# A change to a kernel

A Trainium2 kernel in Tile for eight cores. Each change is traced through the code before it is run; then its result is given, and at the end why.

## The inputs

From the reference program:

~~~python
kernel_name = 'mk_conv_preact_d2_conv_nchw256_r4_8675ad'
~~~

The reference program's inputs, by name, type and shape, before any split over the cores:

~~~text
x: bfloat16 [32, 64, 56, 56]
L0_conv_weight: bfloat16 [64, 64, 3, 3]
L0_conv_scale: bfloat16 [64]
L1_conv_v_reduce: bfloat16 [16, 64]
L1_conv_g_reduce: bfloat16 [16]
L1_conv_b_reduce: bfloat16 [16]
L1_conv_bn_gamma: bfloat16 [16]
L1_conv_bn_beta: bfloat16 [16]
L1_conv_bn_mean: bfloat16 [16]
L1_conv_bn_var: bfloat16 [16]
L1_conv_v_span: bfloat16 [784, 16]
L1_conv_g_span: bfloat16 [784]
L1_conv_b_span: bfloat16 [784]
~~~

## The kernel

This version passes the check below.

~~~python
import contextlib
import numpy as np
import ml_dtypes
from concourse import bass, mybir
from concourse.libnrt import PhysicalAddress, logical_to_physical_core_id, get_dma_mask_from_physical
BF = mybir.dt.bfloat16
F32 = mybir.dt.float32
AF = mybir.ActivationFunctionType
OP = mybir.AluOpType
E = mybir.EngineType
NP = 119
NQ = 117
NPC = 19
CHUNKS = [(0, 0, 1), (0, 1, 2), (0, 3, 3), (0, 6, 2), (1, 0, 3), (1, 3, 3), (1, 6, 1), (1, 7, 1)]
MAXR = 3
EPS = 1e-5
def input_shard_spec():
    return {"x": (("core_a", "core_b", "hbm"), None, None, None)}
def kernel(tc, ins, outs):
    nc = tc.nc
    out = outs[0]
    x = ins["x"]
    ident_d = nc.inline_tensor(np.eye(128, dtype=np.float32).astype(ml_dtypes.bfloat16), name="c_ident")
    pa = np.zeros((128, 128), np.float32)
    pb = np.zeros((128, 2, 128), np.float32)
    for i in range(128):
        for j in range(128):
            if i // 2 == j // 2:
                pa[i, j] = 0.5
            if (i % 64) // 2 == (j % 64) // 2:
                pb[i, j // 64, j] = 0.25
    pair_d = nc.inline_tensor(np.concatenate([pa, pb.reshape(128, 256)], axis=1), name="c_pair")
    e17 = np.zeros((17, NP), np.float32)
    mk = np.zeros((NP, 7), np.float32)
    for f in range(7):
        for j in range(17):
            e17[j, f * 17 + j] = 1.0
            mk[f * 17 + j, 6 - f] = 1.0
    e17_d = nc.inline_tensor(e17, name="c_e17")
    mk_d = nc.inline_tensor(mk, name="c_mask")
    Wp = nc.dram_tensor("wp_tab", [11, 16, 19 * 17], BF)
    Xd = [nc.dram_tensor(f"xpatch{P}", [3, 1241, 128], BF) for P in range(2)]
    recv = [nc.dram_tensor(f"recv{k}", [7, 128, 392 * n], BF) for k, (P, r0, n) in enumerate(CHUNKS)]
    with contextlib.ExitStack() as st:
        cpool = st.enter_context(tc.tile_pool(name="const", bufs=1))
        xpool = st.enter_context(tc.tile_pool(name="xp", bufs=1))
        wk = st.enter_context(tc.tile_pool(name="wk", bufs=2))
        xtp = st.enter_context(tc.tile_pool(name="xt", bufs=2))
        up = st.enter_context(tc.tile_pool(name="u", bufs=3))
        ps8 = st.enter_context(tc.psum_pool(name="ps8", bufs=1))
        rot = [0, 0]
        def banks2():
            j = (rot[0] + 1) // 2 % 3
            rot[0] = 2 * ((rot[0] + 1) // 2) + 2
            return ps8.tile([128, 2, 512], F32, name=f"pair{j}", offset=4096 * j)
        def bank_of6(dt=F32):
            j = rot[0] % 6
            rot[0] += 1
            return ps8.tile([128, 2048 // mybir.dt.size(dt)], dt, name=f"one{j}_{mybir.dt.size(dt)}", offset=2048 * j)
        def bank_small():
            j = 6 + rot[1] % 2
            rot[1] += 1
            return ps8.tile([128, 512], F32, name=f"small{j}", offset=2048 * j)
        xin = [xpool.tile([128, 56, 56], BF, name=f"xin{P}") for P in range(2)]
        def load_x(P):
            for h in range(2):
                nc.sync.dma_start(out=xin[P][:, 28 * h:28 * h + 28, :].rearrange("p h w -> p (h w)"),
                                  in_=x[2 * P:2 * P + 2, :, 28 * h:28 * h + 28, :].rearrange("b c h w -> (b c) (h w)"))
        load_x(0)
        csc = cpool.tile([64, 1], BF, name="csc")
        nc.scalar.dma_start(out=csc[:], in_=ins["L0_conv_scale"][:].rearrange("(p o) -> p o", o=1))
        ident = cpool.tile([128, 128], BF, name="ident")
        nc.scalar.dma_start(out=ident[:], in_=ident_d[:])
        cw = cpool.tile([64, 64, 9], BF, name="cw")
        nc.scalar.dma_start(out=cw[:], in_=ins["L0_conv_weight"][:].rearrange("o i kh kw -> o i (kh kw)"))
        pair = cpool.tile([128, 384], F32, name="pair")
        nc.scalar.dma_start(out=pair[:, :128], in_=pair_d[:, :128])
        epst = cpool.tile([128, 2], F32, name="epst")
        nc.vector.memset(epst[:, 0:1], EPS)
        nc.scalar.activation(out=epst[:, 1:2], in_=epst[:, 0:1], func=AF.Sqrt)
        vs = cpool.tile([112, 7, 16], BF, name="vs")
        load_x(1)
        nc.sync.dma_start(out=vs[:], in_=ins["L1_conv_v_span"][:].rearrange("(ki q) j -> q ki j", ki=7))
        gs = cpool.tile([112, 7], BF, name="gs")
        nc.sync.dma_start(out=gs[:], in_=ins["L1_conv_g_span"][:].rearrange("(ki q) -> q ki", ki=7), allow_slow_non_contiguous=True)
        bs = cpool.tile([112, 7], BF, name="bs")
        nc.sync.dma_start(out=bs[:], in_=ins["L1_conv_b_span"][:].rearrange("(ki q) -> q ki", ki=7), allow_slow_non_contiguous=True)
        vr = cpool.tile([16, 64], BF, name="vr")
        nc.sync.dma_start(out=vr[:], in_=ins["L1_conv_v_reduce"][:])
        sm = cpool.tile([16, 6], BF, name="sm")
        for i, n in enumerate(("g_reduce", "b_reduce", "bn_gamma", "bn_beta", "bn_mean", "bn_var")):
            nc.sync.dma_start(out=sm[:, i:i + 1], in_=ins["L1_conv_" + n][:].rearrange("(p o) -> p o", o=1))
        e17t = cpool.tile([17, NP], F32, name="e17t")
        nc.sync.dma_start(out=e17t[:], in_=e17_d[:])
        mask = cpool.tile([NP, 7], F32, name="mask")
        nc.sync.dma_start(out=mask[:], in_=mk_d[:])
        nc.sync.dma_start(out=pair[:, 128:], in_=pair_d[:, 128:])
        xs = [[xpool.tile([128, 30, 58], BF, name=f"xs{P}{h}") for h in range(2)] for P in range(2)]
        x1f = [xpool.tile([128, 3600], BF, name=f"x1n{P}") for P in range(2)]
        x1n = [t[:, :3360].rearrange("p (h w) -> p h w", w=60) for t in x1f]
        x1 = [xpool.tile([128, 56, 56], BF, name=f"x1_{P}") for P in range(2)]
        for P in range(2):
            for h in range(2):
                nc.gpsimd.memset(xs[P][h][:, 29 * h:29 * h + 1, :], 0.0)
                nc.gpsimd.memset(xs[P][h][:, :, 0:58:57], 0.0)
        zt = cpool.tile([128, 384], BF, name="zt")
        nc.gpsimd.memset(zt[:], 0.0)
        for P in range(2):
            nc.gpsimd.memset(x1n[P][:, :, 56:60], 0.0)
            nc.gpsimd.memset(x1f[P][:, 3360:], 0.0)
        zv = zt[:].rearrange("p (w c) -> p w c", w=3)
        nc.gpsimd.dma_start(out=Wp[0:2].rearrange("k g f -> (k g) f"), in_=zt[:32, :323])
        nc.gpsimd.dma_start(out=Wp[9:11].rearrange("k g f -> (k g) f"), in_=zt[:32, :323])
        for P in range(2):
            nc.gpsimd.dma_start(out=Xd[P][:, 0:61, :].rearrange("w r c -> r w c"), in_=zv[:61])
            nc.gpsimd.dma_start(out=Xd[P][:, 1181:1241, :].rearrange("w r c -> r w c"), in_=zv[:60])
        sgw = cpool.tile([64, 9, 2, 64], BF, name="sgw")
        dsc = cpool.tile([64, 64], BF, name="dsc")
        wc = cpool.tile([128, 9, 64], BF, name="wc")
        def conv_weights_a():
            for h in range(2):
                nc.scalar.activation(out=sgw[:, :, h, :], in_=cw[:].rearrange("o i k -> o k i"), func=AF.Sign)
            nc.vector.tensor_tensor(out=dsc[:], in0=ident[:64, :64], in1=csc[:, 0:1].to_broadcast([64, 64]), op=OP.mult)
        def conv_weights_b():
            ptw = banks2()
            for k in range(9):
                nc.tensor.matmul(ptw[:, k // 8, (k % 8) * 64:(k % 8) * 64 + 64], lhsT=sgw[:, k, :, :].rearrange("o h i -> o (h i)"),
                                 rhs=dsc[:], start=True, stop=True)
            nc.vector.tensor_copy(out=wc[:].rearrange("p k o -> p (k o)"), in_=ptw[:].rearrange("p a b -> p (a b)")[:, :576])
        R = {}
        load = [0.0, 0.0]
        sums = [cpool.tile([128, 2], F32, name=f"sums{P}") for P in range(2)]
        negm = [cpool.tile([128, 1], F32, name=f"negm{P}") for P in range(2)]
        def mean(P):
            for h in range(2):
                nc.vector.tensor_scalar(out=x1[P][:, 28 * h:28 * h + 28, :], in0=xin[P][:, 28 * h:28 * h + 28, :], scalar1=1.0, scalar2=0.0,
                                        op0=OP.mult, op1=OP.add, accum_out=sums[P][:, h:h + 1])
        def mean_pair(P):
            pm = bank_small()
            for h in range(2):
                nc.tensor.matmul(pm[:, :1], lhsT=pair[:, 0:128], rhs=sums[P][:, h:h + 1], start=(h == 0), stop=(h == 1))
            nc.vector.tensor_scalar(out=negm[P][:], in0=pm[:, :1], scalar1=-1.0 / 3136.0, scalar2=None, op0=OP.mult)
        def sign(P, h):
            for (o0, o1, r0) in (((1, 29, 0), (29, 30, 28)) if h == 0 else ((0, 29, 27),)):
                nc.scalar.activation(out=xs[P][h][:, o0:o1, 1:57], in_=xin[P][:, r0:r0 + o1 - o0, :], func=AF.Sign,
                                     bias=negm[P][:, :1], scale=1.0)
        stats = {}
        def conv(P, c):
            if c == 0:
                stats[P] = wk.tile([128, 2, 4, 6], F32, name="stats")
            h, l0 = c // 2, 14 * (c % 2)
            pc = [bank_of6() for _ in range(2)]
            for k in range(10):
                for b in range(2):
                    for s_ in range(2):
                        if k < 9:
                            kh, kw = k // 3, k % 3
                            lhsT = wc[64 * b:64 * b + 64, k, :]
                            rhs = xs[P][h][64 * b:64 * b + 64, l0 + 7 * s_ + kh:l0 + 7 * s_ + kh + 7, kw:kw + 56]
                        else:
                            lhsT = ident[64 * b:64 * b + 64, 64 * b:64 * b + 64]
                            rhs = xin[P][64 * b:64 * b + 64, 14 * c + 7 * s_:14 * c + 7 * s_ + 7, :]
                        nc.tensor.matmul(pc[b][64 * s_:64 * s_ + 64, :392], lhsT=lhsT, rhs=rhs, start=(k == 0), stop=(k == 9))
                yield
            for b in range(2):
                for s_ in range(2):
                    dst = x1[P][64 * b:64 * b + 64, 14 * c + 7 * s_:14 * c + 7 * s_ + 7, :].rearrange("p h w -> p (h w)")
                    src = pc[b][64 * s_:64 * s_ + 64, :392]
                    if b == 1 and s_ == 1:
                        nc.vector.tensor_copy(out=dst, in_=src)
                    else:
                        nc.scalar.copy(out=dst, in_=src)
                nc.vector.bn_stats(out=stats[P][:, b, c, :], in_=pc[b][:, :392])
        def normalize(P):
            mv = wk.tile([128, 2, 2], F32, name="mv")
            for b in range(2):
                nc.vector.bn_aggr(out=mv[:, b, :], in_=stats[P][:, b].rearrange("p a b -> p (a b)"))
            msq = wk.tile([128, 2], F32, name="msq")
            nc.vector.tensor_tensor(out=msq[:], in0=mv[:, :, 0], in1=mv[:, :, 0], op=OP.mult)
            nc.vector.tensor_tensor(out=mv[:, :, 1], in0=mv[:, :, 1], in1=msq[:], op=OP.add)
            yield
            pm = bank_small()
            for b in range(2):
                nc.tensor.matmul(pm[:, :2], lhsT=pair[:, 128 + 128 * b:256 + 128 * b], rhs=mv[:, b, :], start=(b == 0), stop=(b == 1))
            g = wk.tile([128, 5], F32, name="g5")
            nc.vector.tensor_copy(out=g[:, 0:2], in_=pm[:, :2])
            nc.vector.scalar_tensor_tensor(out=g[:, 2:3], in0=g[:, 0:1], scalar=g[:, 0:1], in1=g[:, 1:2], op0=OP.mult, op1=OP.subtract)
            yield
            nc.scalar.activation(out=g[:, 2:3], in_=g[:, 2:3], func=AF.Sqrt, scale=-1.0, bias=epst[:, 0:1])
            yield
            nc.vector.reciprocal(out=g[:, 3:4], in_=g[:, 2:3])
            nc.vector.scalar_tensor_tensor(out=g[:, 4:5], in0=g[:, 0:1], scalar=-1.0, in1=g[:, 3:4], op0=OP.mult, op1=OP.mult)
            for h in range(2):
                (nc.vector if P == 0 else nc.gpsimd).tensor_scalar(out=x1n[P][:, 28 * h:28 * h + 28, 0:56], in0=x1[P][:, 28 * h:28 * h + 28, :],
                                        scalar1=g[:, 3:4], scalar2=g[:, 4:5], op0=OP.mult, op1=OP.add)
            yield
        def transposes(P, h):
            xts = wk.tile([112, 3, 5, 128], BF, name="xts")
            for b in range(3):
                pt = bank_of6(BF)[:].rearrange("p (k c) -> p k c", c=128)
                for k in range(5):
                    o = 1680 * h + 3 * k + b
                    nc.tensor.transpose(pt[:, k, :], x1f[P][:, o:o + 15 * 127 + 1:15], ident[:])
                src = pt[:112, :5, :].rearrange("p k c -> p (k c)")
                dst = xts[:, b].rearrange("p k c -> p (k c)")
                yield
                nc.vector.tensor_copy(out=dst, in_=src)
                load[1] += 400
                nc.sync.dma_start(out=Xd[P][b, 61 + 560 * h:621 + 560 * h, :].rearrange("(p k) c -> p (k c)", k=5), in_=dst)
        def rmaps(P):
            pr = [bank_of6() for _ in range(2)]
            xr = x1n[P].rearrange("p (r f) (a t) -> p f t r a", f=7, t=3)
            for tt in range(3):
                for f in range(7):
                    for b in range(2):
                        nc.tensor.matmul(pr[b][:, 152 * tt:152 * tt + 152].rearrange("p (r a) -> p r a", a=NPC),
                                         lhsT=WR[64 * b:64 * b + 64, 17 * f:17 * f + 128],
                                         rhs=xr[64 * b:64 * b + 64, f, 2 - tt, :, 0:NPC], start=(f == 0), stop=(f == 6),
                                         skip_group_check=True)
            yield
            r = wk.tile([NP, 2, 456], BF, name="r", bufs=1)
            for b in range(2):
                nc.scalar.activation(out=r[:, b], in_=pr[b][:NP, :456], func=AF.Relu, bias=stv[:, 1:2], scale=stv[:, 0:1])
            R[P] = xpool.tile([NP, 7, 2, 3, 152], BF, name=f"R{P}")
            eng = nc.vector if P == 0 else nc.gpsimd
            load[0] += 811
            for n in range(7):
                eng.tensor_scalar(out=R[P][:, n].rearrange("p b t m -> p (b t m)"), in0=r[:].rearrange("p b m -> p (b m)"),
                                  scalar1=mask[:, n:n + 1], scalar2=None, op0=OP.mult)
        U = {}
        def load_xt(k):
            P, r0, nr = CHUNKS[k]
            xt = xtp.tile([NQ, MAXR, NPC, 128], BF, name="xt")
            s = Xd[P][0:1, 0, :]
            for rr in range(nr):
                for p in range(3):
                    srcap = bass.AP(tensor=s.tensor, offset=p * 1241 * 128 + 7 * (r0 + rr) * 20 * 128,
                                    ap=[[20 * 128, 13], [128, 3], [1, NPC * 128]])
                    nc.sync.dma_start(out=xt[39 * p:39 * p + 39, rr].rearrange("p n c -> p (n c)"), in_=srcap)
            return xt
        def ugen(k, tt, xt):
            nr = CHUNKS[k][2]
            u = up.tile([NP, MAXR * NPC, 128], BF, name="U")
            U[(k, tt)] = u
            m = nr * NPC * 2
            xv = xt[:, :nr].rearrange("p r n (b c) -> p (r n b) c", b=2)
            uv = u[:, :nr * NPC].rearrange("p n (b c) -> p (n b) c", b=2)
            for gp in range(8):
                ps = banks2()
                for gi in range(2):
                    g = 2 * gp + gi
                    nc.tensor.matmul(ps[:, gi, :4 * m].rearrange("p (n d) -> p n d", d=4), lhsT=T[:, tt, g, :],
                                     rhs=xv[:, :, 4 * g:4 * g + 4], start=True, stop=True)
                dst = uv[:, :, 8 * gp:8 * gp + 8].rearrange("p m (g d) -> p g m d", g=2)
                src = ps[:NP, :, :4 * m].rearrange("p g (m d) -> p g m d", d=4)
                ca, cd = 8 * m * 0.833 + 51, 8 * m * 1.04 + 65
                if load[0] + ca <= load[1] + cd:
                    nc.scalar.copy(out=dst, in_=src)
                    load[0] += ca
                else:
                    nc.vector.tensor_copy(out=dst, in_=src)
                    load[1] += cd
                yield
        def reduce(k, tt):
            P, r0, nr = CHUNKS[k]
            u = U.pop((k, tt))
            t = 2 - tt
            wn = NPC if 3 * (NPC - 1) + t < 56 else NPC - 1
            for rr in range(nr):
                ps = bank_small()
                for n in range(wn):
                    nc.tensor.matmul(ps[:, 14 * n:14 * n + 14].rearrange("p (b f) -> p b f", b=2), lhsT=u[:, rr * NPC + n, :],
                                     rhs=R[P][:, :, :, tt, (r0 + rr) * NPC + n].rearrange("p f b -> p b f"), start=True, stop=True,
                                     skip_group_check=True)
                    if n % 7 == 6:
                        yield
                for b in range(2):
                    src = ps[64 * b:64 * b + 64, :14 * wn].rearrange("p (w b f) -> p b f w", b=2, f=7)[:, b]
                    dst = x1[P][64 * b:64 * b + 64, 7 * (r0 + rr):7 * (r0 + rr) + 7, t:56:3]
                    nc.vector.tensor_tensor(out=dst, in0=src, in1=dst, op=OP.add)
                    load[1] += 133 * 1.04 + 65
                yield
        def drive(*gens, side=None):
            gens = [g for g in gens if g is not None]
            while gens:
                for g in list(gens):
                    try:
                        next(g)
                    except StopIteration:
                        gens.remove(g)
                if side is not None:
                    next(side, None)
        def steps(g, n):
            for _ in range(n):
                next(g, None)
        sq = cpool.tile([16, 64], F32, name="sq")
        ssr = cpool.tile([16, 1], F32, name="ssr")
        sqs = cpool.tile([112, 7, 16], F32, name="sqs")
        ss = cpool.tile([112, 7], F32, name="ss")
        tmp16 = cpool.tile([16, 2], F32, name="tmp16")
        st17 = cpool.tile([17, 2], F32, name="st17")
        nc.gpsimd.memset(st17[:, 0:1], 0.0)
        nc.gpsimd.memset(st17[:, 1:2], 1.0)
        wrd = cpool.tile([16, 2, 64], BF, name="wrd")
        WR = cpool.tile([128, 230], BF, name="WR")
        nc.gpsimd.memset(WR[:], 0.0)
        stv = cpool.tile([NP, 2], F32, name="stv")
        Wt = cpool.tile([112, 19, 17], BF, name="Wt")
        nc.gpsimd.memset(Wt[:], 0.0)
        T = cpool.tile([NQ, 3, 16, 128], BF, name="T")
        nc.gpsimd.memset(T[:, :, :, NP:], 0.0)
        def weights_a():
            nc.vector.tensor_tensor(out=sqs[:], in0=vs[:], in1=vs[:], op=OP.mult)
            nc.vector.tensor_reduce(out=ss[:], in_=sqs[:], axis=mybir.AxisListType.X, op=OP.add)
            nc.vector.tensor_tensor(out=sq[:], in0=vr[:], in1=vr[:], op=OP.mult)
            nc.vector.tensor_reduce(out=ssr[:], in_=sq[:], axis=mybir.AxisListType.X, op=OP.add)
            nc.scalar.activation(out=ss[:], in_=ss[:], func=AF.Sqrt)
            nc.scalar.activation(out=ssr[:], in_=ssr[:], func=AF.Sqrt)
            nc.scalar.activation(out=tmp16[:, 0:1], in_=sm[:, 5:6], func=AF.Sqrt, bias=epst[:16, 0:1])
        def weights_b():
            nc.vector.reciprocal(out=ss[:], in_=ss[:])
            nc.vector.tensor_tensor(out=ss[:], in0=ss[:], in1=gs[:], op=OP.mult)
            nc.vector.tensor_tensor(out=Wt[:, 6:13, 0:16], in0=vs[:], in1=ss[:].unsqueeze(2).to_broadcast([112, 7, 16]), op=OP.mult)
            nc.vector.tensor_copy(out=Wt[:, 6:13, 16], in_=bs[:])
            nc.sync.dma_start(out=Wp[2:9].rearrange("k g f -> (k g) f"), in_=Wt[:].rearrange("p e j -> p (e j)"))
            for qw in range(9):
                a, p = qw // 3, qw % 3
                src = Wp[0:1, :, 0:NP]
                srcap = bass.AP(tensor=src.tensor, offset=qw * 16 * 323, ap=[[17, 13], [323, 48], [1, NP]])
                nc.sync.dma_start(out=T[39 * p + a:39 * p + 39:3, :, :, :NP].rearrange("q t g f -> q (t g) f"), in_=srcap)
            nc.vector.reciprocal(out=ssr[:], in_=ssr[:])
            nc.vector.tensor_tensor(out=ssr[:], in0=ssr[:], in1=sm[:, 0:1], op=OP.mult)
            for h in range(2):
                nc.vector.tensor_scalar(out=wrd[:, h, :], in0=vr[:], scalar1=ssr[:, :1], scalar2=None, op0=OP.mult)
            nc.vector.reciprocal(out=tmp16[:, 0:1], in_=tmp16[:, 0:1])
            nc.vector.tensor_tensor(out=st17[:16, 0:1], in0=tmp16[:, 0:1], in1=sm[:, 2:3], op=OP.mult)
            nc.vector.tensor_tensor(out=tmp16[:, 1:2], in0=sm[:, 1:2], in1=sm[:, 4:5], op=OP.subtract)
            nc.vector.tensor_tensor(out=tmp16[:, 1:2], in0=tmp16[:, 1:2], in1=st17[:16, 0:1], op=OP.mult)
            nc.vector.tensor_tensor(out=st17[:16, 1:2], in0=tmp16[:, 1:2], in1=sm[:, 3:4], op=OP.add)
        def weights_c():
            pw = bank_small()
            nc.tensor.matmul(pw[:, :16], lhsT=wrd[:].rearrange("j h c -> j (h c)"), rhs=ident[:16, :16], start=True, stop=True)
            nc.vector.tensor_copy(out=WR[:, 102:118], in_=pw[:, :16])
            pst = bank_small()
            nc.tensor.matmul(pst[:NP, :2], lhsT=e17t[:], rhs=st17[:], start=True, stop=True)
            nc.vector.tensor_copy(out=stv[:], in_=pst[:NP, :2])
        ms = tc.manual_schedule(engines={E.PE, E.Activation, E.DVE, E.SP})
        ms.__enter__()
        mean(0)
        conv_weights_a()
        mean_pair(0)
        conv_weights_b()
        sign(0, 0)
        sign(0, 1)
        mean(1)
        weights_a()
        drive(conv(0, 0))
        mean_pair(1)
        weights_b()
        sign(1, 0)
        drive(conv(0, 1))
        sign(1, 1)
        drive(conv(0, 2))
        weights_c()
        drive(conv(0, 3))
        cv = [conv(1, c) for c in range(4)]
        nm = normalize(0)
        next(nm)
        steps(cv[0], 5)
        next(nm)
        next(nm)
        steps(cv[0], 4)
        drive(nm)
        drive(transposes(0, 0))
        drive(cv[0])
        drive(transposes(0, 1))
        xts_ = {0: load_xt(0)}
        drive(cv[1])
        drive(rmaps(0))
        xts_[1] = load_xt(1)
        drive(cv[2])
        drive(cv[3])
        def side():
            yield from normalize(1)
            for _ in range(24):
                yield
            for h in range(2):
                yield from transposes(1, h)
            yield from rmaps(1)
        sd = side()
        with tc.collective(replica_groups=[list(range(8))], shared_outs=[r_[:] for r_ in recv], sems=len(CHUNKS)) as cc:
            def send(k):
                P, r0, nr = CHUNKS[k]
                src = x1[P][:, 7 * r0:7 * (r0 + nr), :].rearrange("p h w -> p (h w)")
                for arm in tc.SwitchCoreId([E.Pool, E.SP], n=256):
                    rank = arm.logical % 8
                    base = arm.logical - rank
                    dst_p = logical_to_physical_core_id(base, arm.node_id_4)
                    pa_ = PhysicalAddress.from_phys(dst_p, node_id=arm.node_id_4)
                    if rank == 0:
                        if k == 0:
                            cc.wait_entry_barrier(synchronizes=[r_[:] for r_ in recv])
                        nc.sync.dma_start(out=out[2 * P:2 * P + 2, :, 7 * r0:7 * (r0 + nr), :].rearrange("b c h w -> (b c) (h w)"), in_=src)
                        inc = 0
                        for r in range(1, 8):
                            sp = logical_to_physical_core_id(base + r, arm.node_id_4)
                            inc += bin(get_dma_mask_from_physical(sp, dst_p)).count("1")
                        for j in ([k - 1] if k else []) + ([k] if k == len(CHUNKS) - 1 else []):
                            Pj, rj, nj = CHUNKS[j]
                            cc.wait_inc(cc.sems[j], inc, acquire=[recv[j][:]])
                            dstap = bass.AP(tensor=out[0:1, 0:1, 0:1, 0:1].tensor, offset=(4 + 2 * Pj) * 64 * 3136 + 7 * rj * 56,
                                            ap=[[3136, 128], [4 * 64 * 3136, 7], [1, 392 * nj]])
                            nc.sync.dma_start(out=dstap, in_=recv[j][:].rearrange("r p f -> p r f"))
                    else:
                        cc.remote_dma(recv[k][rank - 1], src, remote_sem=cc.sems[k], pid=pa_.pnc, routing_id=pa_.rid,
                                      dma_engine_mask=get_dma_mask_from_physical(int(arm) % 128, dst_p))
            prev = None
            for k in range(len(CHUNKS)):
                if k + 1 < len(CHUNKS) and k + 1 not in xts_:
                    xts_[k + 1] = load_xt(k + 1)
                for tt in range(3):
                    drive(ugen(k, tt, xts_[k]), reduce(*prev) if prev else None, side=sd)
                    if prev and prev[1] == 2:
                        send(prev[0])
                    prev = (k, tt)
            drive(reduce(*prev))
            send(prev[0])
        ms.__exit__(None, None, None)
~~~

## The check

Each version is built for the chip and then run in the instruction-level simulator with its race detector on. The run must end, and the outputs must be finite and agree with the reference within bounds. A version can fail by a data race, a semaphore race, a deadlock, NaN or inf, wrong values, a read of memory that it has not written, or a refusal by the build. The simulator fills memory that was never written with NaN and refuses most reads of bytes that still belong to an earlier tile. Tile gives a tile its slot at its first write; tiles of one tag take their slots in the order in which the code first writes them, while other ready work may be reordered; a deadlock over slots is found when the kernel is built. The race detector takes semaphore waits and drains, with what follows from them, as order. Queue order serves between TensorE's matmuls and transposes, except in the row-tile case below; on another engine it does not order a compute instruction's write after an earlier compute instruction's read, whatever the distance. It also counts as data races, when nothing orders them, two engines on one PSUM bank and 32-partition quadrant, reads included; two matmuls from different row tiles of one tiling mode into one bank and quadrant; and two Pool instructions in which different Q7 cores both read or both write the same 16 partitions, the cores being counted from each operand's start partition. A wait on an engine's compute instruction covers its earlier compute instructions. Most reads of SBUF or PSUM bytes last written under another tensor's name are refused, padding included.

## Change 1, to the kernel above

~~~diff
--- before.py
+++ after.py
@@ -22,14 +22,14 @@
     x = ins["x"]
     ident_d = nc.inline_tensor(np.eye(128, dtype=np.float32).astype(ml_dtypes.bfloat16), name="c_ident")
     pa = np.zeros((128, 128), np.float32)
-    pb = np.zeros((128, 2, 128), np.float32)
+    pb = np.zeros((128, 128), np.float32)
     for i in range(128):
         for j in range(128):
             if i // 2 == j // 2:
                 pa[i, j] = 0.5
             if (i % 64) // 2 == (j % 64) // 2:
-                pb[i, j // 64, j] = 0.25
-    pair_d = nc.inline_tensor(np.concatenate([pa, pb.reshape(128, 256)], axis=1), name="c_pair")
+                pb[i, j] = 0.25
+    pair_d = nc.inline_tensor(np.concatenate([pa, pb], axis=1), name="c_pair")
     e17 = np.zeros((17, NP), np.float32)
     mk = np.zeros((NP, 7), np.float32)
     for f in range(7):
@@ -57,34 +57,34 @@
             j = rot[0] % 6
             rot[0] += 1
             return ps8.tile([128, 2048 // mybir.dt.size(dt)], dt, name=f"one{j}_{mybir.dt.size(dt)}", offset=2048 * j)
-        def bank_small():
+        def bank_small(dt=F32):
             j = 6 + rot[1] % 2
             rot[1] += 1
-            return ps8.tile([128, 512], F32, name=f"small{j}", offset=2048 * j)
+            return ps8.tile([128, 2048 // mybir.dt.size(dt)], dt, name=f"small{j}_{mybir.dt.size(dt)}", offset=2048 * j)
         xin = [xpool.tile([128, 56, 56], BF, name=f"xin{P}") for P in range(2)]
         def load_x(P):
             for h in range(2):
                 nc.sync.dma_start(out=xin[P][:, 28 * h:28 * h + 28, :].rearrange("p h w -> p (h w)"),
                                   in_=x[2 * P:2 * P + 2, :, 28 * h:28 * h + 28, :].rearrange("b c h w -> (b c) (h w)"))
         load_x(0)
-        csc = cpool.tile([64, 1], BF, name="csc")
-        nc.scalar.dma_start(out=csc[:], in_=ins["L0_conv_scale"][:].rearrange("(p o) -> p o", o=1))
-        ident = cpool.tile([128, 128], BF, name="ident")
-        nc.scalar.dma_start(out=ident[:], in_=ident_d[:])
         cw = cpool.tile([64, 64, 9], BF, name="cw")
         nc.scalar.dma_start(out=cw[:], in_=ins["L0_conv_weight"][:].rearrange("o i kh kw -> o i (kh kw)"))
-        pair = cpool.tile([128, 384], F32, name="pair")
+        pair = cpool.tile([128, 256], F32, name="pair")
         nc.scalar.dma_start(out=pair[:, :128], in_=pair_d[:, :128])
+        ident = cpool.tile([128, 128], BF, name="ident")
+        nc.gpsimd.dma_start(out=ident[:], in_=ident_d[:])
+        csc = cpool.tile([64, 1], BF, name="csc")
+        nc.gpsimd.dma_start(out=csc[:], in_=ins["L0_conv_scale"][:].rearrange("(p o) -> p o", o=1))
         epst = cpool.tile([128, 2], F32, name="epst")
         nc.vector.memset(epst[:, 0:1], EPS)
         nc.scalar.activation(out=epst[:, 1:2], in_=epst[:, 0:1], func=AF.Sqrt)
         vs = cpool.tile([112, 7, 16], BF, name="vs")
-        load_x(1)
         nc.sync.dma_start(out=vs[:], in_=ins["L1_conv_v_span"][:].rearrange("(ki q) j -> q ki j", ki=7))
         gs = cpool.tile([112, 7], BF, name="gs")
         nc.sync.dma_start(out=gs[:], in_=ins["L1_conv_g_span"][:].rearrange("(ki q) -> q ki", ki=7), allow_slow_non_contiguous=True)
         bs = cpool.tile([112, 7], BF, name="bs")
         nc.sync.dma_start(out=bs[:], in_=ins["L1_conv_b_span"][:].rearrange("(ki q) -> q ki", ki=7), allow_slow_non_contiguous=True)
+        load_x(1)
         vr = cpool.tile([16, 64], BF, name="vr")
         nc.sync.dma_start(out=vr[:], in_=ins["L1_conv_v_reduce"][:])
         sm = cpool.tile([16, 6], BF, name="sm")
@@ -99,12 +99,12 @@
         x1f = [xpool.tile([128, 3600], BF, name=f"x1n{P}") for P in range(2)]
         x1n = [t[:, :3360].rearrange("p (h w) -> p h w", w=60) for t in x1f]
         x1 = [xpool.tile([128, 56, 56], BF, name=f"x1_{P}") for P in range(2)]
+        zt = cpool.tile([128, 384], BF, name="zt")
+        nc.gpsimd.memset(zt[:], 0.0)
         for P in range(2):
             for h in range(2):
                 nc.gpsimd.memset(xs[P][h][:, 29 * h:29 * h + 1, :], 0.0)
                 nc.gpsimd.memset(xs[P][h][:, :, 0:58:57], 0.0)
-        zt = cpool.tile([128, 384], BF, name="zt")
-        nc.gpsimd.memset(zt[:], 0.0)
         for P in range(2):
             nc.gpsimd.memset(x1n[P][:, :, 56:60], 0.0)
             nc.gpsimd.memset(x1f[P][:, 3360:], 0.0)
@@ -131,6 +131,7 @@
         load = [0.0, 0.0]
         sums = [cpool.tile([128, 2], F32, name=f"sums{P}") for P in range(2)]
         negm = [cpool.tile([128, 1], F32, name=f"negm{P}") for P in range(2)]
+        posm = cpool.tile([128, 1], F32, name="posm")
         def mean(P):
             for h in range(2):
                 nc.vector.tensor_scalar(out=x1[P][:, 28 * h:28 * h + 28, :], in0=xin[P][:, 28 * h:28 * h + 28, :], scalar1=1.0, scalar2=0.0,
@@ -139,8 +140,18 @@
             pm = bank_small()
             for h in range(2):
                 nc.tensor.matmul(pm[:, :1], lhsT=pair[:, 0:128], rhs=sums[P][:, h:h + 1], start=(h == 0), stop=(h == 1))
+            if P == 1:
+                nc.vector.tensor_scalar(out=posm[:], in0=pm[:, :1], scalar1=1.0 / 3136.0, scalar2=None, op0=OP.mult)
+                return
             nc.vector.tensor_scalar(out=negm[P][:], in0=pm[:, :1], scalar1=-1.0 / 3136.0, scalar2=None, op0=OP.mult)
         def sign(P, h):
+            if P == 1:
+                sg = wk.tile([128, 29, 56], BF, name="sg", bufs=1)
+                o0, r0 = (1, 0) if h == 0 else (0, 27)
+                src = xin[P][:, r0:r0 + 29, :]
+                nc.gpsimd.tensor_scalar(out=sg[:], in0=src, scalar1=posm[:, :1], scalar2=-1.0, op0=OP.is_gt, op1=OP.add)
+                nc.gpsimd.scalar_tensor_tensor(out=xs[P][h][:, o0:o0 + 29, 1:57], in0=src, scalar=posm[:, :1], in1=sg[:], op0=OP.is_ge, op1=OP.add)
+                return
             for (o0, o1, r0) in (((1, 29, 0), (29, 30, 28)) if h == 0 else ((0, 29, 27),)):
                 nc.scalar.activation(out=xs[P][h][:, o0:o1, 1:57], in_=xin[P][:, r0:r0 + o1 - o0, :], func=AF.Sign,
                                      bias=negm[P][:, :1], scale=1.0)
@@ -164,12 +175,10 @@
                 yield
             for b in range(2):
                 for s_ in range(2):
-                    dst = x1[P][64 * b:64 * b + 64, 14 * c + 7 * s_:14 * c + 7 * s_ + 7, :].rearrange("p h w -> p (h w)")
-                    src = pc[b][64 * s_:64 * s_ + 64, :392]
-                    if b == 1 and s_ == 1:
-                        nc.vector.tensor_copy(out=dst, in_=src)
-                    else:
-                        nc.scalar.copy(out=dst, in_=src)
+                    nc.scalar.copy(out=x1[P][64 * b:64 * b + 64, 14 * c + 7 * s_:14 * c + 7 * s_ + 7, :].rearrange("p h w -> p (h w)"),
+                                   in_=pc[b][64 * s_:64 * s_ + 64, :392])
+            yield
+            for b in range(2):
                 nc.vector.bn_stats(out=stats[P][:, b, c, :], in_=pc[b][:, :392])
         def normalize(P):
             mv = wk.tile([128, 2, 2], F32, name="mv")
@@ -180,10 +189,11 @@
             nc.vector.tensor_tensor(out=mv[:, :, 1], in0=mv[:, :, 1], in1=msq[:], op=OP.add)
             yield
             pm = bank_small()
+            nc.tensor.matmul(pm[:, :4], lhsT=pair[:, 128:256], rhs=mv[:].rearrange("p b s -> p (b s)"), start=True, stop=True)
+            yield
+            g = wk.tile([128, 5], F32, name="g5")
             for b in range(2):
-                nc.tensor.matmul(pm[:, :2], lhsT=pair[:, 128 + 128 * b:256 + 128 * b], rhs=mv[:, b, :], start=(b == 0), stop=(b == 1))
-            g = wk.tile([128, 5], F32, name="g5")
-            nc.vector.tensor_copy(out=g[:, 0:2], in_=pm[:, :2])
+                nc.vector.tensor_copy(out=g[64 * b:64 * b + 64, 0:2], in_=pm[64 * b:64 * b + 64, 2 * b:2 * b + 2])
             nc.vector.scalar_tensor_tensor(out=g[:, 2:3], in0=g[:, 0:1], scalar=g[:, 0:1], in1=g[:, 1:2], op0=OP.mult, op1=OP.subtract)
             yield
             nc.scalar.activation(out=g[:, 2:3], in_=g[:, 2:3], func=AF.Sqrt, scale=-1.0, bias=epst[:, 0:1])
@@ -197,7 +207,7 @@
         def transposes(P, h):
             xts = wk.tile([112, 3, 5, 128], BF, name="xts")
             for b in range(3):
-                pt = bank_of6(BF)[:].rearrange("p (k c) -> p k c", c=128)
+                pt = (bank_of6(BF) if b < 2 else bank_small(BF))[:].rearrange("p (k c) -> p k c", c=128)
                 for k in range(5):
                     o = 1680 * h + 3 * k + b
                     nc.tensor.transpose(pt[:, k, :], x1f[P][:, o:o + 15 * 127 + 1:15], ident[:])
@@ -344,45 +354,53 @@
             pst = bank_small()
             nc.tensor.matmul(pst[:NP, :2], lhsT=e17t[:], rhs=st17[:], start=True, stop=True)
             nc.vector.tensor_copy(out=stv[:], in_=pst[:NP, :2])
+        def warm(n):
+            pw = bank_small()
+            for _ in range(n):
+                nc.tensor.matmul(pw[:, :384], lhsT=zt[:, :128], rhs=zt[:, :384], start=True, stop=True)
         ms = tc.manual_schedule(engines={E.PE, E.Activation, E.DVE, E.SP})
         ms.__enter__()
+        warm(22)
         mean(0)
         conv_weights_a()
         mean_pair(0)
         conv_weights_b()
         sign(0, 0)
         sign(0, 1)
+        warm(6)
         mean(1)
         weights_a()
-        drive(conv(0, 0))
+        cv = {(P, c): conv(P, c) for P in range(2) for c in range(4)}
+        steps(cv[0, 0], 11)
         mean_pair(1)
         weights_b()
+        drive(cv[0, 0])
         sign(1, 0)
-        drive(conv(0, 1))
+        drive(cv[0, 1])
         sign(1, 1)
-        drive(conv(0, 2))
+        drive(cv[0, 2])
         weights_c()
-        drive(conv(0, 3))
-        cv = [conv(1, c) for c in range(4)]
+        drive(cv[0, 3])
         nm = normalize(0)
         next(nm)
-        steps(cv[0], 5)
+        steps(cv[1, 0], 11)
         next(nm)
-        next(nm)
-        steps(cv[0], 4)
+        steps(cv[1, 1], 10)
         drive(nm)
         drive(transposes(0, 0))
-        drive(cv[0])
         drive(transposes(0, 1))
+        drive(cv[1, 0])
         xts_ = {0: load_xt(0)}
-        drive(cv[1])
+        steps(cv[1, 1], 1)
+        steps(cv[1, 2], 10)
+        drive(cv[1, 1])
         drive(rmaps(0))
+        drive(cv[1, 2])
         xts_[1] = load_xt(1)
-        drive(cv[2])
-        drive(cv[3])
+        drive(cv[1, 3])
         def side():
             yield from normalize(1)
-            for _ in range(24):
+            for _ in range(28):
                 yield
             for h in range(2):
                 yield from transposes(1, h)
~~~

### Trace

1. The diff, in its order.
   - `pb` becomes [128,128], and `pair` shrinks from 384 to 256 columns.
   - `bank_small` takes a dtype; its names become `small{j}_{size}` on banks 6 and 7.
   - `ident` and `csc` loads move to the Pool queue; `load_x(1)` moves after `bs`; the `zt` memset moves earlier.
   - `posm` is new. `mean_pair(1)` writes it, and `sign(1, h)` runs on Pool through a new tag `sg` (bufs=1).
   - `conv` makes all four copies on ScalarE, then has a new `yield`, then `bn_stats`.
   - `normalize` uses one matmul to `pm[:, :4]`, a new `yield`, and two half-partition copies into `g`.
   - `transposes` takes two banks from `bank_of6` and a third from `bank_small(BF)`.
   - `warm(n)` is new. The main order is rebuilt with `cv[P, c]`, and the `side` wait grows from 24 to 28.

2. Pair matrix. Row i, column j holds 0.25 where `(i % 64) // 2 == (j % 64) // 2`, four rows per column. Columns 0:2 of `pm` are the statistics of b=0 and 2:4 those of b=1. Partitions 64b to 64b+63 take columns 2b:2b+2. The old `pb[i, j // 64, j]` selected b from j//64, so the values are the same. `mv` is [128,2,2] contiguous, so "p b s -> p (b s)" gives 4 columns. Closed.

3. Does the Pool sign give the three right values? For x > m: (1 − 1) + 1 = 1. For x = m: (0 − 1) + 1 = 0. For x < m: (0 − 1) + 0 = −1. `posm` is the plus mean. Rows: h=0 writes 1:30 from 0:29, which matches the old 1:29 and 29:30 pieces; h=1 writes 0:29 from 27:56. All operands are SBUF, and `posm` is written by VectorE from PSUM, so Pool never touches PSUM. The second `sg` use takes the same slot after the first release, and both uses are on Pool in order. Pool reads partitions in the same 16-partition split it wrote. Closed.

4. `warm` reads `zt[:, :128]` and `zt[:, :384]`, both inside the 384 columns memset by Pool; Tile places that wait. Output is 384 fp32 in one bank, every matmul with start and stop. The PSUM result is never read, which harms nothing. `ident` and `csc` on Pool are loaded in full before their readers by tracked dependencies.

5. Small banks, by rot[1]: `warm(22)` 6, `mean_pair(0)` 7, `warm(6)` 6, `mean_pair(1)` 7, `weights_c` 6 and 7, `normalize(0)` 6, `transposes(0,0)` 7, `transposes(0,1)` 6. `pm` of `normalize(0)` on bank 6 is last read inside `drive(nm)`, ahead of both transposes. The BF tile has 1024 elements, 640 used, 1280 bytes. No holder outlives its turn here.

6. The six rotating banks. How many trips does `conv` now have before `bn_stats`? The k loop yields 10 times; the copies are followed by the 11th yield. So `steps(cv, 11)` emits the copies and leaves `bn_stats` for the next resume, and `steps(cv, 10)` leaves the copies too.
   - `conv_weights_b`: rot[0] 0, pair0 on banks 0 and 1, rot 2.
   - `cv[0,0]`: banks 2, 3, rot 4. `steps(..., 11)`, then `drive(cv[0, 0])` emits its `bn_stats` before anything reuses 2 or 3.
   - `cv[0,1]`: 4, 5, rot 6. `cv[0,2]`: 0, 1, rot 8. `cv[0,3]`: 2, 3, rot 10. Each is driven to its end.
   - `steps(cv[1, 0], 11)`: banks 4, 5, rot 12; two `bn_stats` outstanding.
   - `steps(cv[1, 1], 10)`: banks 0, 1, rot 14; copies and `bn_stats` outstanding.
   - `drive(transposes(0, 0))`: banks 2, 3, rot 16. `cv[0,3]` is finished, so these are free.
   - `drive(transposes(0, 1))`: 16 % 6 = 4, then 5, rot 18.
   - `drive(cv[1, 0])` only follows after that.

7. Does the tile of `transposes(0,1)` on bank 4 wait on something behind itself? The new tile `one4_2` at offset 8192 covers the bytes of `one4_4`, the `pc[0]` of `cv[1,0]`. That tile's last accessor is `nc.vector.bn_stats(out=stats[P][:, b, c, :], in_=pc[b][:, :392])`, emitted by `drive(cv[1, 0])`. The first transpose into bank 4 therefore needs that `bn_stats` done before it may take the bytes.

   On VectorE, listed in `tc.manual_schedule(engines={E.PE, E.Activation, E.DVE, E.SP})`, the written order is: the copies of `transposes(0,0)`, then `nc.vector.tensor_copy(out=dst, in_=src)` for bank 4 of `transposes(0,1)`, its copies for bank 5 and the small bank, and then `bn_stats` of `cv[1,0]`. The copy for bank 4 needs the transposes into bank 4. The ring is: transpose on bank 4 → `bn_stats` of `cv[1,0]` → earlier VectorE copy → transpose on bank 4. The Trainium skill's PSUM page states the VectorE queue is strict FIFO, so the copy cannot be passed at run time.

8. Does the old order resolve the count? There, three banks went to each transposes call, `cv[0]` held 4 and 5, `transposes(0,0)` took 0, 1, 2, and `drive(cv[0])` came before `transposes(0,1)` took 3, 4, 5. The release stood ahead in the old order; the swap of those two lines removed that.

9. The next spot: `steps(cv[1, 2], 10)` takes 18 % 6 = 0 and 1 while `cv[1,1]` still owes `bn_stats` on them. Between these points VectorE has nothing that needs `cv[1,2]`, so the TensorE work would only wait for VectorE, with no ring. `rmaps(0)` then takes 2, 3, whose transposes are copied. `cv[1,3]` takes 4, 5. These add no second ring.

10. Weighing. Values, operands, Pool order and small banks close. The bank 4 ring depends on fixed written order on TensorE and VectorE and on no timing. The slot wait would be found as the kernel is built. A stale read of `pc` would be the other form if the overlapping tile were let in, but slot release after all accessors makes the ring come first. The forecast is a deadlock over bank 4 between `transposes(0, 1)` and the postponed `bn_stats` of `cv[1, 0]`.

Verdict before the run: it deadlocks (chance of passing: 5 in 100).

### Result

The version was refused by the build.

~~~text
ValueError: I-343: Engine Pool is invalid for TensorScalarPtr instruction. Must be DVE. A scalar_tensor_tensor runs only on the Vector engine (DVE), and the compiler refuses the program. Use nc.vector.scalar_tensor_tensor
~~~

## Trying a fix

The message refuses an instruction on Engine Pool and says that a scalar_tensor_tensor runs only on DVE. The only such call on Pool is `nc.gpsimd.scalar_tensor_tensor` in `sign`, which the change added for P == 1; the two in `normalize` are on `nc.vector`. Pool already runs `tensor_scalar` with pointer scalars in `normalize(1)`, so a repair can supply the same is_ge and add in forms that Pool takes: a `tensor_scalar` into `xs`, then a `tensor_tensor` add of `sg`. Moving the call to VectorE would undo what the change set out to do. The ring over bank 4 of step 7 stands behind this refusal: rot[0] is 16 at `transposes(0, 1)`, while `cv[1, 0]` still owes `bn_stats` on banks 4 and 5. So `drive(cv[1, 0])` goes ahead of it, as in the old order.

~~~diff
--- before.py
+++ after.py
@@ -151,5 +151,7 @@
                 src = xin[P][:, r0:r0 + 29, :]
                 nc.gpsimd.tensor_scalar(out=sg[:], in0=src, scalar1=posm[:, :1], scalar2=-1.0, op0=OP.is_gt, op1=OP.add)
-                nc.gpsimd.scalar_tensor_tensor(out=xs[P][h][:, o0:o0 + 29, 1:57], in0=src, scalar=posm[:, :1], in1=sg[:], op0=OP.is_ge, op1=OP.add)
+                dst = xs[P][h][:, o0:o0 + 29, 1:57]
+                nc.gpsimd.tensor_scalar(out=dst, in0=src, scalar1=posm[:, :1], scalar2=None, op0=OP.is_ge)
+                nc.gpsimd.tensor_tensor(out=dst, in0=dst, in1=sg[:], op=OP.add)
                 return
             for (o0, o1, r0) in (((1, 29, 0), (29, 30, 28)) if h == 0 else ((0, 29, 27),)):
@@ -389,6 +391,6 @@
         drive(nm)
         drive(transposes(0, 0))
+        drive(cv[1, 0])
         drive(transposes(0, 1))
-        drive(cv[1, 0])
         xts_ = {0: load_xt(0)}
         steps(cv[1, 1], 1)
~~~

Pool keeps the sign: 1 + 0, 0 + 1 − 1 and 0 − 1 give 1, 0 and −1, exact in bf16, with no new tile. All operands start at partition 0, so the cores keep their split, and Tile orders the in-place add. The swap releases banks 4 and 5 before they are taken again. Left open are whether Pool takes the comparisons, and whether `cv[1, 2]` may wait for the later-written `bn_stats` of `cv[1, 1]`. Chance of passing: 79 in 100.

The patched version passed the check.

The run confirms that Pool takes the comparisons and the add, and that `cv[1, 2]` may wait for the later `bn_stats` of `cv[1, 1]`. The patch cures the refusal; the patched version was not run on a chip. The swap was not tested alone, so its need is not proven. It gives up the delay of that `bn_stats` past `transposes(0, 1)`. Driving `cv[1, 0]` to its end in place of `steps(cv[1, 0], 11)` would also write that `bn_stats` before banks 4 and 5 are taken again; this was not run.

## Why change 1 failed

An engine runs only the instructions that the build accepts for it; the message gives the limit for this one, and shapes, memory and values do not matter to it. Before the change, `sign` ran for both P as an `activation` on ScalarE, so Pool met no such line.

For the banks, a tile placed over the bytes of an earlier one waits for that tile's last use. The old order wrote that use first.

On a chip. The build refuses this version, so no program exists and nothing reaches a chip.

The trace in hindsight. Step 3 went wrong. It worked out the values of the two Pool lines, noted "All operands are SBUF" and wrote "Closed". It checked that Pool stays out of PSUM, but never whether Pool can run each named instruction. The printed code gave a warning: in `normalize` both `scalar_tensor_tensor` calls are on `nc.vector`, while the work that Pool takes there for P = 1 is `tensor_scalar`.

Steps 6 and 7 hold: the bank count is right, and the wait that they describe follows from how overlapping tiles are placed. The deadlock is therefore likely in the failing version too, but it was not run: the refusal came first, and the patched version already had the swap. Step 10 ranked it first because the illegal instruction had been passed over.

To carry over. When a change moves work to another engine, check each instruction by name against what that engine is shown to run, before checking its values; `scalar_tensor_tensor` is Vector only.
